# A change to a kernel

A Trainium2 kernel in raw Bass. Each change is traced through the code before it is run; then its result is given, and at the end why.

## The inputs

The reference program's inputs, by name, type and shape:

~~~text
x: float32 [8, 512, 256]
condB_tauraws: float32 [8]
cond_256: float32 [8, 64]
condB_bn2: float32 [8]
cond_1024: float32 [8, 256]
itok_B_0_2: int32 [8]
L0_cond_tau_ctx: float32 []
L0_cond_Wg: float32 [256, 512]
L0_cond_bg: float32 [256]
L0_cond_Wn1: float32 [64, 256]
L0_cond_bn1: float32 [64]
L0_cond_Wsoma: float32 [256, 256]
L0_cond_bsoma: float32 [256]
L0_cond_Wtemp: float32 [256, 256]
L0_cond_btemp: float32 [256]
L0_cond_Wout: float32 [256, 256]
L0_cond_gamma: float32 [256]
L0_cond_beta: float32 [256]
L1_cond_expert_wi: float32 [4, 256, 1024]
L1_cond_expert_wo: float32 [4, 1024, 256]
L1_cond_share_wi: float32 [3, 256, 1024]
L1_cond_share_wo: float32 [3, 1024, 256]
L1_cond_gate_vecs: float32 [3, 4]
L1_cond_gate_w1: float32 [1024, 256]
L1_cond_gate_w2: float32 [256, 4]
~~~

## The kernel

This version passes the check below. Parts that the changes do not touch are left out, as marked.

~~~python
from contextlib import ExitStack
import numpy as np
import concourse.bass as bass
from concourse import mybir
ALU = mybir.AluOpType
ACT = mybir.ActivationFunctionType
F32 = mybir.dt.float32
F32R = mybir.dt.float32r
I32 = mybir.dt.int32
AX_X = mybir.AxisListType.X
P = 128
B, T, E = 8, 512, 256
CT = E // P
D = 8
# ... lines 15 to 27 left out
LAG = 2
NU = 4
TT = T // P
LN_EPS = 1e-5
W_N1, W_N2, W_GATE, W_SUM, W_SOMA, W_TEMP, W_OUT, W_ALL = np.cumsum(
    [0, CT * P, P, CT * E, CT * E, CT * E, CT * E, CT * E]).tolist()
W_PARTS = (slice(0, W_GATE), slice(W_GATE, W_SOMA), slice(W_SOMA, W_TEMP), slice(W_TEMP, W_ALL))
(C_BG, C_BSOMA, C_BTEMP, C_GAMMA, C_BETA, C_BN1, C_BN2, C_BLEND, C_TAU, C_GV, C_ALL) = np.cumsum(
    [0, CT, CT, CT, CT, CT, 1, 1, CT * D, D + 1, TYPES * NE]).tolist()
# ... lines 37 to 96 left out
HALF = T // 2
# ... lines 98 to 114 left out
        orders = ([], [])
# ... lines 116 to 127 left out
def build(nc, x, w_ctx, params, types_row, types_all, shared_wi, shared_wo, expert_wi, expert_wo,
# ... lines 129 to 132 left out
    with ExitStack() as ctx:
        def sb(name, shape, dt=F32):
            return ctx.enter_context(nc.sbuf_tensor(name, shape, dt))
        def sem(name):
            return ctx.enter_context(nc.semaphore(name))
# ... lines 138 to 146 left out
        wc_hi = sb("wc_hi", [P, W_ALL], F32R)
        wc_lo = sb("wc_lo", [P, W_ALL], F32R)
        gw1 = sb("gw1", [P, 8, E])
        y = sb("y", [P, 5, CT, T])
        x2 = sb("x2", [P, 2, CT, T])
# ... lines 152 to 170 left out
        soma = sb("soma", [P, CT, T])
        gates = sb("gates", [P, CT, T])
        trace = sb("trace", [P, CT, T])
        modh = sb("modh", [P, T])
# ... lines 175 to 177 left out
        normed = sb("normed", [P, TT, E])
# ... lines 179 to 191 left out
        stats = sb("stats", [P, TT, 6])
        meanvar = sb("meanvar", [P, TT, 2])
# ... lines 194 to 197 left out
        ps_up = [ctx.enter_context(nc.psum_tensor(f"ps_up{i}", [P, T], F32)) for i in range(NU)]
        ps_down = [ctx.enter_context(nc.psum_tensor(f"ps_down{i}", [P, T], F32)) for i in range(CT)]
        ps_aux = [ctx.enter_context(nc.psum_tensor(f"ps_aux{i}", [P, T], F32)) for i in range(2)]
# ... lines 201 to 210 left out
        wc_ready = sems("wc_ready", len(W_PARTS))
# ... lines 212 to 282 left out
        open_modh = sem("open_modh")
# ... lines 284 to 291 left out
        open_trace = sem("open_trace")
        open_sum = sem("open_sum")
        open_part = sem("open_part")
        open_total = sem("open_total")
        open_tgate = sem("open_tgate")
        open_tsig = sem("open_tsig")
# ... lines 298 to 300 left out
        open_x1_hi = sem("open_x1_hi")
        open_soma1 = sem("open_soma1")
        open_x1_split = sem("open_x1_split")
        open_x1_done = sem("open_x1_done")
        open_out = sem("open_out")
        open_stats = sem("open_stats")
# ... lines 307 to 317 left out
        open_turned_in = sem("open_turned_in")
# ... lines 319 to 340 left out
        x1_hi, x1_lo = x1_hi_all[:, :, EDGE1:EDGE1 + T], x1_lo_all[:, :, EDGE1:EDGE1 + T]
# ... lines 342 to 346 left out
        def half(h):
            return slice(h * HALF, (h + 1) * HALF)
        def col(c, i=0):
            return par[:, c + i:c + i + 1]
# ... lines 351 to 386 left out
        def _(sp):
# ... lines 388 to 479 left out
            def beside(step, k, p):
# ... lines 481 to 486 left out
                elif step.startswith("modb"):
# ... lines 488 to 490 left out
                    if q >= 2:
                        sp.wait_ge(ema_in, (n - 1) * (2 * D) + 4 * (q - 1))
# ... lines 493 to 503 left out
                elif step == "store":
                    sp.wait_ge(mixed, f * 8 + 8)
                    sp.dma_start(out[f], x2[:, p.f_parity, :, :].rearrange("p c t -> p (c t)")).then_inc(out_stored, 16)
# ... lines 507 to 531 left out
        def _(pe):
# ... lines 533 to 536 left out
            def up_rest(ps, w_hi, parity, tokens):
                for c in range(CT):
                    mm = pe.matmul(ps, w_hi[c], x2_lo[:, parity, c, tokens], start=False, stop=c == CT - 1)
                return mm
            def up(b, at, parity, tokens=None, done=True, last=False):
# ... lines 542 to 553 left out
                ps = ps_up[at % NU][:, tokens]
                def weights(c):
                    if at >= AGAIN:
                        return [w[:, c, j * P:(j + 1) * P] for w in again_wi[u % 2]]
                    cols = slice(c * UF + j * P, c * UF + (j + 1) * P)
                    return wi_hi[:, u % 2, cols], wi_lo[:, u % 2, cols]
                for c in range(CT):
                    w_hi, w_lo = weights(c)
                    if opens and k == 0:
                        pe.wait_ge(open_x2_hi, tokens.start // HALF * CT + c + 1)
# ... lines 564 to 569 left out
                mm = up_rest(ps, [weights(c)[0] for c in range(CT)], parity, tokens)
                if done:
                    mm.then_inc(up_done, 1)
            def down(b, at, last=False):
# ... lines 574 to 583 left out
                for c in range(CT):
                    cols = slice(j * E + c * P, j * E + (c + 1) * P)
# ... lines 586 to 592 left out
                    bank = ps_down[c][:, tokens]
                    if at == LAST_SLOTS - 1 and c == 1:
                        pe.wait_ge(hid_ready, b * SLOTS + (at + 1))
                        pe.matmul(banks[0][0], banks[0][1], hid_lo[:, at % NU, tokens], start=False, stop=True)\
                            .then_inc(last_down, 1)
                        banks = []
                    if SLOTS <= at < AGAIN:
                        bank = ps_aux[1][:, c * HALF:(c + 1) * HALF]
                        start, stop = start and c == 0, stop and c == CT - 1
                    banks.append((bank, w_hi[:, cols], stop))
                    pe.matmul(bank, w_hi[:, cols], hid_hi[:, at % NU, tokens], start=start, stop=False)
                    pe.matmul(bank, w_lo[:, cols], hid_hi[:, at % NU, tokens], start=False, stop=False)
                pe.wait_ge(hid_ready, b * SLOTS + (at + 1))
                for bank, w, stop in banks:
# ... lines 607 to 612 stand in the diff
                    up(b + 1, k + LAG - SLOTS, 1 - parity)
                if b == 0 and k == 0:
                    pe.wait_ge(open_modh, 2)
                down(b, k, last)
            def modulation(ps):
                at = slice(W_N2, W_N2 + P)
                pe.matmul(ps, wc_hi[:, at], modh_hi[:, :], start=True, stop=False)
                return pe.matmul(ps, wc_hi[:, at], modh_lo[:, :], start=False, stop=True)
            def project(p, stage, terms):
                for m in range(CT):
                    if later(p.aux[m][stage]):
                        pe.wait_ge(aux_free[m], p.aux[m][stage])
                    for i, (w, xh, xl) in enumerate(terms):
                        at = slice(w + m * P, w + (m + 1) * P)
                        mm = product(ps_aux[m][:, :], wc_hi[:, at], wc_lo[:, at], xh, xl, i == 0, i == len(terms) - 1)
                    mm.then_inc(aux_ready[m], 1)
            def gate_product(ps, m, xh, xl, edge=EDGE):
                for i, (w, c, back) in enumerate(((W_SUM, 0, 0), (W_GATE, 0, 1), (W_GATE, 1, 1), (W_SUM, 1, 0))):
                    at = slice(w + c * E + m * P, w + c * E + (m + 1) * P)
                    tokens = slice(edge - back, edge - back + T)
                    mm = product(ps[:, :], wc_hi[:, at], wc_lo[:, at], xh[:, c, tokens], xl[:, c, tokens], i == 0, i == 3)
                return mm
            def beside(step, k, p):
                n, f = p.n, p.f
                x_terms = lambda w: [(w + c * E, xg_hi[:, c, :], xg_lo[:, c, :]) for c in range(CT)]
                c_terms = lambda w: [(w + c * E, ct_hi[:, c, :], ct_lo[:, c, :]) for c in range(CT)]
                if step == "soma":
                    project(p, "soma", x_terms(W_SOMA))
                elif step == "mod_hidden":
# ... lines 642 to 644 left out
                    for c in range(CT):
                        at = slice(W_N1 + c * P, W_N1 + (c + 1) * P)
                        mm = product(ps_aux[0][:, :], wc_hi[:, at], wc_lo[:, at], xg_hi[:, c, :], xg_lo[:, c, :],
                                     c == 0, c == CT - 1)
                    mm.then_inc(aux_ready[0], 1)
                elif step == "mod":
                    if n == 1:
                        pe.wait_ge(open_soma1, CT)
                    pe.wait_ge(modh_split, n)
                    if n == 1:
                        pe.wait_ge(wc_ready[0], 1)
                    if later(p.aux[1]["mod"]):
                        pe.wait_ge(aux_free[1], p.aux[1]["mod"])
                    modulation(ps_aux[1][:, :]).then_inc(aux_ready[1], 1)
                elif step == "wgate":
                    xh, xl, edge = (xg_hi_all, xg_lo_all, EDGE) if n > 1 else (x1_hi_all, x1_lo_all, EDGE1)
                    for m in range(CT):
                        if later(p.aux[m]["wgate"]):
                            pe.wait_ge(aux_free[m], p.aux[m]["wgate"])
                        gate_product(ps_aux[m], m, xh, xl, edge).then_inc(aux_ready[m], 1)
                elif step == "tgate":
                    if n == 1:
                        pe.wait_ge(wc_ready[3], 1)
                    pe.wait_ge(temp_hi_ready, n)
                    at = [[slice(W_TEMP + c * E + m * P, W_TEMP + c * E + (m + 1) * P) for c in range(CT)] for m in range(CT)]
                    for m in range(CT):
                        if later(p.aux[m]["tgate"]):
                            pe.wait_ge(aux_free[m], p.aux[m]["tgate"])
                        for c in range(CT):
                            pe.matmul(ps_aux[m][:, :], wc_hi[:, at[m][c]], ct_hi[:, c, :], start=c == 0, stop=False)
                            pe.matmul(ps_aux[m][:, :], wc_lo[:, at[m][c]], ct_hi[:, c, :], start=False, stop=False)
                    pe.wait_ge(temp_split, n)
                    for m in range(CT):
                        for c in range(CT):
                            mm = pe.matmul(ps_aux[m][:, :], wc_hi[:, at[m][c]], ct_lo[:, c, :], start=False, stop=c == CT - 1)
                        mm.then_inc(aux_ready[m], 1)
                elif step == "out":
                    pe.wait_ge(sg_hi_ready, n)
                    places = [(t, c, slice(t * P, (t + 1) * P), slice(W_OUT + c * E, W_OUT + (c + 1) * E))
                              for t in range(TT) for c in range(CT)]
                    for t, c, tok, at in places:
                        if t % 2 == 0 and c == 0 and later(p.aux[t // 2]["out"]):
                            pe.wait_ge(aux_free[t // 2], p.aux[t // 2]["out"])
                        place = ps_aux[t // 2][:, (t % 2) * E:(t % 2 + 1) * E]
                        pe.matmul(place, xg_hi[:, c, tok], wc_hi[:, at], start=t % 2 == 0 and c == 0, stop=False)
                        pe.matmul(place, xg_hi[:, c, tok], wc_lo[:, at], start=False, stop=False)
                    pe.wait_ge(sg_split, n)
                    for t, c, tok, at in places:
                        mm = pe.matmul(ps_aux[t // 2][:, (t % 2) * E:(t % 2 + 1) * E], xg_lo[:, c, tok], wc_hi[:, at],
                                       start=False, stop=t % 2 == 1 and c == CT - 1)
                        if t % 2 == 1 and c == CT - 1:
                            mm.then_inc(aux_ready[t // 2], 1)
                elif step == "turn":
                    pe.wait_ge(normed_ready, n)
                    for c in range(CT):
                        if later(p.aux[c]["turn"]):
                            pe.wait_ge(aux_free[c], p.aux[c]["turn"])
                        for t in range(TT):
                            mm = pe.transpose(ps_aux[c][:, t * P:(t + 1) * P], normed[:, t, c * P:(c + 1) * P], ident[:, :])
                        mm.then_inc(aux_ready[c], 1)
                elif step == "gate_hidden":
                    if later(p.aux[0]["gate_hidden"]):
                        pe.wait_ge(aux_free[0], p.aux[0]["gate_hidden"])
                    if final(f):
                        pe.wait_ge(gate_part, f * 8 + 8)
                        pe.matmul(ps_aux[0][:, 0:E], ones[:, :], gpart[:, :], start=True, stop=True).then_inc(aux_ready[0], 1)
                    else:
                        pe.wait_ge(gate_part_hi_ready, f + 1)
                        pe.matmul(ps_aux[0][:, 0:E], ones_r[:, :], gpart_hi, start=True, stop=False)
                        pe.wait_ge(gate_part_split, f + 1)
                        pe.matmul(ps_aux[0][:, 0:E], ones_r[:, :], gpart_lo, start=False, stop=True)\
                            .then_inc(aux_ready[0], 1)
            def context(ps, w, xh, xl, start, stop, m=0):
                at = slice(w + m * P, w + (m + 1) * P)
                return product(ps, wc_hi[:, at], wc_lo[:, at], xh, xl, start, stop)
# ... lines 720 to 734 stand in the diff
                    at = d * CT + c
                    if d == 0:
                        pe.wait_ge(open_soma0, c + 1)
                    pe.wait_ge(open_diag, at + 1)
                    pe.wait_ge(open_trace, at + 1)
                    pe.matmul(ps_down[c][:, :], diag[:, at * P:(at + 1) * P], open_traces[d % len(open_traces)][:, c, :],
                              start=(d == 0), stop=(d == SUMMED - 1)).then_inc(open_sum, 1)
            def open_somas(m):
                for c in range(CT):
                    mm = context(ps_down[m][:, :], W_SOMA + c * E, xg_hi[:, c, :], xg_lo[:, c, :], c == 0, c == CT - 1, m)
                mm.then_inc(open_soma, 1)
            def gates_back(c):
                pe.wait_ge(open_pre, CT)
                pe.wait_ge(gated_ready, c + 1)
                for t in range(TT):
                    mm = pe.transpose(ps_aux[t // 2][:, (t % 2) * E + c * P:(t % 2) * E + (c + 1) * P],
                                      gates[:, c, t * P:(t + 1) * P], ident[:, :])
                mm.then_inc(open_gates_back, 1)
            def turn_in(d):
# ... lines 754 to 756 left out
                elif d >= 3:
                    pe.wait_ge(open_trace, (d - 2 + 1) * CT)
                for t in range(TT):
                    pe.wait_ge(open_scaled, i * TT + t + 1)
                    for c in range(CT):
                        mm = pe.transpose(ps_up[(d + 1) % 2 * CT + c][:, t * P:(t + 1) * P], scaled[i % 2][:, t, c * P:(c + 1) * P],
                                          ident[:, :])
                mm.then_inc(open_turned_in, 1)
            def open_gate(h):
                for c in range(CT):
                    pe.wait_ge(open_total, h * CT + c + 1)
                    for m in range(CT):
                        mm = pe.matmul((ps_aux, ps_up)[h][m][:, half(h)], late_wc[:, c * E + m * P:c * E + (m + 1) * P],
                                       open_total_of[:, c, half(h)], start=c == 0, stop=c == CT - 1)
                        if c == CT - 1:
                            mm.then_inc(open_tgate, 1)
            def open_project(h):
# ... lines 774 to 785 stand in the diff
                    for c in range(CT):
                        mm = pe.transpose(bank[:, c * HALF + t * P:c * HALF + (t + 1) * P],
                                          normed[:, 2 * h + t, c * P:(c + 1) * P], ident[:, :])
                mm.then_inc(open_turn, 1)
            def opening():
                pe.wait_ge(ones_ready, 1)
                fill("x")
                pe.wait_ge(wc_loaded[0], 16)
                pe.wait_ge(x_loaded[0], 16)
                for c in range(CT):
                    mm = pe.matmul(ps_up[0][:, :], raw_wc[:, W_N1 + c * P:W_N1 + (c + 1) * P], x_of(0)[:, c, :], start=c == 0,
                                   stop=c == CT - 1)
                mm.then_inc(open_hidden, 1)
                for i, (w, c, back) in enumerate(((W_SUM, 0, 0), (W_GATE, 0, 1), (W_GATE, 1, 1), (W_SUM, 1, 0))):
                    pe.wait_ge(open_weights, 1 + back)
                    mm = pe.matmul(ps_aux[0][:, back:T], raw_wc[:, w + c * E:w + c * E + P], x_of(0)[:, c, 0:T - back],
                                   start=i == 0, stop=i == 3)
                mm.then_inc(open_wgate, 1)
                pe.wait_ge(open_modh, 1)
                pe.matmul(ps_up[1][:, :], raw_wc[0:H1, W_N2:W_N2 + P], modh[0:H1, :], start=True, stop=True).then_inc(open_mod, 1)
                pe.wait_ge(x_ready, 1)
                pe.wait_ge(wc_ready[1], 1)
                gate_product(ps_aux[1], 1, xg_hi_all, xg_lo_all).then_inc(open_wgate, 1)
                pe.wait_ge(open_select, OPEN_SPREAD)
                pe.wait_ge(mod_ready, 1)
                for d in range(OPEN_SPREAD):
                    pe.matmul(ps_up[d][:, :], select[:, d, :], mod[:, :], start=True, stop=True).then_inc(open_spread, 1)
                pe.wait_ge(ident_loaded, 16)
                for t in range(TT):
                    mm = pe.matmul(ps_up[1][:, t * D:(t + 1) * D], mod[:, t * P:(t + 1) * P], ident[0:D, 0:D], start=True,
                                   stop=True)
                mm.then_inc(open_modt_sum, 1)
                pe.wait_ge(wc_ready[2], 1)
                gates_back(0)
                open_somas(0)
                gates_back(1)
                open_somas(1)
                turn_in(1)
                turn_in(2)
                trace_sum(0)
                for d in range(1, 4):
                    turn_in(d + 2)
                    trace_sum(d)
                turn_in(6)
                turn_in(7)
                for d in range(4, SUMMED):
# ... lines 832 to 851 stand in the diff
            drive("tensor", mixture, beside)
        @block.scalar
        def _(act):
            def hi(out_ap, in_ap):
                return act.activation(out_ap, in_ap, ACT.Copy)
            def both(t):
                return t[:, :, :]
            def wi_round(u):
                act.wait_ge(wi_loaded[u % 2], 16 * (u // 2 + 1))
                if u > 1:
                    act.wait_ge(up_done, (u - 1) * UT)
# ... lines 863 to 872 left out
            def late_weights_round():
                act.wait_ge(wc_loaded[3], 16)
                hi(wc_hi[:, W_PARTS[3]], late_wc).then_inc(wc_hi_ready, 1)
            def tile_round(j):
                act.wait_ge(ex_loaded[j % 2], 16 * (j // 2 + 1))
                if j == 1:
                    act.wait_ge(wc_ready[3], 1)
                hi(ex[:, j % 2, 0, :].bitcast(F32R), ex[:, j % 2, 1, :]).then_inc(ex_hi_ready, 1)
            def relu(b, k, last=False):
                tokens = slot_of(k, last)[1]
                act.wait_ge(up_done, b * SLOTS + (k + 1))
                if later(b * SLOTS + (k + 1 - NU)):
                    act.wait_ge(down_done, b * SLOTS + (k + 1 - NU))
                act.activation(hid_hi[:, k % NU, tokens], ps_up[k % NU][:, tokens], ACT.Relu).then_inc(hid_hi_ready, 1)
            def read_out(b, ffn, parity):
# ... lines 888 to 893 left out
                for c in range(CT):
                    scale = wa_now[:, 0:1] if ffn == NS else 1.0
                    act.activation(y[:, y_at((ffn + 1) % (NS + 1), parity), c, tokens], ps_down[c][:, tokens], ACT.Copy, scale=scale)\
                        .then_inc(y_ready, 1)
            def mixture(b, k, parity, last):
                if k % TPF == 0 and 0 < k < SLOTS:
                    read_out(b, k // TPF - 1, parity)
                if k + LAG < (LAST_SLOTS if last else SLOTS):
                    relu(b, k + LAG, last)
                elif not last:
                    relu(b + 1, k + LAG - SLOTS)
# ... lines 905 to 913 left out
            def beside(step, k, p):
# ... lines 915 to 918 left out
                elif step == "soma":
                    for c in range(CT):
                        act.wait_ge(aux_ready[c], p.aux[c]["soma"] + 1)
                        act.activation(soma[:, c, :], ps_aux[c][:, :], ACT.Gelu, bias=col(C_BSOMA, c))\
                            .then_inc(aux_free[c], 1)
                elif step == "mod_hidden":
                    act.wait_ge(aux_ready[0], p.aux[0]["mod_hidden"] + 1)
                    act.activation(modh[:, :], ps_aux[0][:, :], ACT.Gelu, bias=col(C_BN1)).then_inc(aux_free[0], 1)
                    act.wait_ge(aux_free[0], p.aux[0]["mod_hidden"] + 1)
                    hi(modh_hi[:, :], modh[:, :]).then_inc(modh_hi_ready, 1)
                elif step == "mod":
# ... lines 930 to 933 left out
                    act.activation(mod[:, :], mod[:, :], ACT.Copy, bias=0.5).then_inc(mod_ready, 1)
                elif step == "wgate":
                    for c in range(CT):
                        act.wait_ge(aux_free[c], p.aux[c]["wgate"] + 1)
                        act.activation(gates[:, c, :], gates[:, c, :], ACT.Sigmoid, bias=col(C_BG, c)).then_inc(wgate_ready, 1)
# ... lines 939 to 943 left out
                elif step == "temp_hi":
                    act.wait_ge(ema_sum, (n - 1) * (2 * D) + 2 * D)
                    hi(both(ct_hi), both(temporal)).then_inc(temp_hi_ready, 1)
                elif step == "sg_hi":
                    act.wait_ge(sg_ready, (n - 1) * 2 + 2)
                    hi(both(xg_hi), both(gates)).then_inc(sg_hi_ready, 1)
                elif step == "ln_sqrt":
                    act.wait_ge(meanvar_ready, n)
                    act.activation(std[:, :], meanvar[:, :, 1], ACT.Sqrt, bias=eps[:, :]).then_inc(std_ready, 1)
                elif step == "turn":
                    if later((n - 1) * 16):
                        act.wait_ge(out_stored, (n - 1) * 16)
                    for c in range(CT):
                        act.wait_ge(aux_ready[c], p.aux[c]["turn"] + 1)
                        act.activation(x2[:, p.n_parity, c, :], ps_aux[c][:, :], ACT.Identity, bias=col(C_BETA, c),
                                       scale=col(C_GAMMA, c)).then_inc(aux_free[c], 1)
                elif step == "x2_hi":
                    act.wait_ge(x2_ready, n * 2 + 2)
                    hi(both(x2_hi[:, p.n_parity, :, :]), both(x2[:, p.n_parity, :, :])).then_inc(x2_hi_ready, 1)
# ... lines 963 to 965 left out
                elif step == "gate_exp":
                    act.wait_ge(gate_max, f + 1)
                    act.activation(gsig[:, :], logits[:, :], ACT.Sigmoid, bias=gmax[:, :]).then_inc(gate_sig, 1)
            def fetch_table(function):
                act.activation(warmth[:, :], eps[:, :], function).then_inc(warm, 1)
            def opening():
                act.wait_ge(par_loaded, 16)
                act.activation(alpha[:, :], par[:, C_TAU:C_TAU + D + 1], ACT.Exp).then_inc(alpha_exp, 1)
                act.wait_ge(consts_ready, 1)
                for c in range(CT):
                    act.activation(blend_w[:, c, :], par[:, C_BLEND + c * D:C_BLEND + (c + 1) * D], ACT.Exp,
                                   bias=soft[:, c:c + 1], accum_out=soft[:, 2 + c:3 + c]).then_inc(alpha_exp, 1)
                for t in range(TYPES):
                    act.activation(pairs[:, t, :], par[:, C_GV + t * NE:C_GV + (t + 1) * NE], ACT.Exp,
                                   bias=soft[:, 4 + t:5 + t], scale=10.0, accum_out=soft[:, 7 + t:8 + t])\
# ... lines 981 to 985 left out
                act.activation(modh[:, :], ps_up[0][:, :], ACT.Gelu, bias=col(C_BN1)).then_inc(open_modh, 1)
                act.wait_ge(open_weights, 2 * CT)
                for at in (slice(W_SUM, W_SOMA), slice(W_GATE, W_SUM)):
                    hi(wc_hi[:, at], raw_wc[:, at]).then_inc(wc_hi_ready, 1)
                act.wait_ge(wc_loaded[0], 16)
                hi(wc_hi[:, W_PARTS[0]], raw_wc[:, W_PARTS[0]]).then_inc(wc_hi_ready, 1)
# ... lines 992 to 994 left out
                hi(wc_hi[:, W_PARTS[2]], raw_wc[:, W_PARTS[2]]).then_inc(wc_hi_ready, 1)
# ... lines 996 to 1003 left out
                act.activation(mod[:, :], ps_up[1][0:D, :], ACT.Sigmoid, bias=par[0:D, C_BN2:C_BN2 + 1]).then_inc(mod_ready, 1)
                act.wait_ge(open_pre, 1)
                act.activation(gates[:, 0, :], gates[:, 0, :], ACT.Sigmoid, bias=col(C_BG, 0)).then_inc(open_wsig, 1)
# ... lines 1007 to 1009 left out
                act.activation(gates[:, 1, :], gates[:, 1, :], ACT.Sigmoid, bias=col(C_BG, 1)).then_inc(open_wsig, 1)
                def open_soma_out(c):
                    act.wait_ge(open_soma, c + 1)
                    act.activation(soma[:, c, :], ps_down[c][:, :], ACT.Gelu, bias=col(C_BSOMA, c)).then_inc(open_soma0, 1)
                def next_x_round():
                    act.wait_ge(x_loaded[1], 16)
                    hi(both(x1_hi), both(x_of(1))).then_inc(open_x1_hi, 1)
                def scale_gates(d):
# ... lines 1018 to 1022 left out
                    for t in range(TT):
                        act.activation(scaled[i % 2][:, t, :], ps_aux[t // 2][:, (t % 2) * E:(t % 2 + 1) * E], ACT.Copy,
                                       scale=modt[:, t, d:d + 1]).then_inc(open_scaled, 1)
                act.wait_ge(open_modt_sum, 1)
                act.activation(modt[:, :, :].rearrange("p t d -> p (t d)"), ps_up[1][:, 0:TT * D], ACT.Copy, bias=0.5)\
                    .then_inc(open_modt, 1)
                act.wait_ge(warm, 2)
                fetch_table(ACT.Gelu)
# ... lines 1031 to 1034 left out
                for d in range(3, D):
# ... lines 1036 to 1042 left out
                def base(c):
                    act.activation(x2[:, 0, c, :], x_of(0)[:, c, :], ACT.Identity, bias=col(C_BETA, c)).then_inc(open_base, 1)
                def open_temporal_gate(h):
                    for m in range(CT):
                        act.wait_ge(open_tgate, h * CT + m + 1)
                        act.activation(gates[:, m, half(h)], (ps_aux, ps_up)[h][m][:, half(h)], ACT.Sigmoid, bias=col(C_BTEMP, m))\
                            .then_inc(open_tsig, 1)
                def open_root(h):
                    act.wait_ge(open_meanvar, h + 1)
                    act.activation(std[:, 2 * h:2 * h + 2], meanvar[:, 2 * h:2 * h + 2, 1], ACT.Sqrt, bias=eps[:, :])\
                        .then_inc(open_std, 1)
                def x2_round(h):
                    for c in range(CT):
                        act.wait_ge((open_resid, x2_ready)[c], h + 1)
                        hi(x2_hi[:, 0, c, half(h)], x2[:, 0, c, half(h)]).then_inc(open_x2_hi, 1)
                open_temporal_gate(0)
                base(0)
                open_temporal_gate(1)
                act.wait_ge(warm, 4)
                fetch_table(ACT.Sqrt)
                open_root(0)
                base(1)
                open_root(1)
                x2_round(0)
# ... lines 1067 to 1079 stand in the diff
            drive("scalar", mixture, beside)
        @block.vector
        def _(dve):
            def lo(out_ap, in_ap, hi_ap):
                return dve.tensor_tensor(out_ap, in_ap, f32(hi_ap), ALU.subtract)
            def both(t):
                return t[:, :, :]
            def relu_lo(b, k, last=False):
                tokens = slot_of(k, last)[1]
                dve.wait_ge(hid_hi_ready, b * SLOTS + (k + 1))
                dve.scalar_tensor_tensor(hid_lo[:, k % NU, tokens], ps_up[k % NU][:, tokens], 0.0, f32(hid_hi[:, k % NU, tokens]),
# ... lines 1091 to 1100 left out
            def add_expert_b(b, tokens, done, tiles=range(CT)):
                dve.wait_ge(down_done, b * SLOTS + SLOTS)
                dve.wait_ge(y_ready, b * 8 + 8)
                for c in tiles:
                    dve.scalar_tensor_tensor(y[:, 0, c, tokens], ps_down[c][:, tokens], wa_now[:, 1:2], y[:, 0, c, tokens],
# ... lines 1106 to 1120 left out
            def mixture(b, k, parity, last):
                if k == 0 and b > 0:
                    add_expert_b(b - 1, slice(0, T), experts_ready)
                if k + LAG < (LAST_SLOTS if last else SLOTS):
                    relu_lo(b, k + LAG, last)
                elif not last:
                    relu_lo(b + 1, k + LAG - SLOTS)
# ... lines 1128 to 1137 left out
            def mix(f, parity, i):
# ... lines 1139 to 1141 left out
                for c in range(CT):
                    if at:
                        dve.wait_ge(mixed, f * 8 + (2 * at - 1 + c))
                    dve.scalar_tensor_tensor(x2[:, parity, c, :], y[:, y_at(i, parity), c, :], g[:, i:i + 1], x2[:, parity, c, :],
# ... lines 1146 to 1176 left out
            def ema_scan(n, d, c):
                dve.wait_ge(ema_in, (n - 1) * (2 * D) + (2 * d + 1 + c))
# ... lines 1179 to 1181 left out
            def beside(step, k, p):
# ... lines 1183 to 1186 left out
                elif step == "wgate_scan":
                    for c in range(CT):
                        dve.wait_ge(aux_ready[c], p.aux[c]["wgate"] + 1)
                        gate_scan(c).then_inc(aux_free[c], 1)
                        if n == 1 and c == 0:
                            dve.wait_ge(wc_hi_ready, 5)
                            lo(wc_lo[:, W_PARTS[3]], late_wc, wc_hi[:, W_PARTS[3]]).then_inc(wc_ready[3], 1)
                elif step == "mod_hidden_lo":
                    dve.wait_ge(modh_hi_ready, n)
                    lo(modh_lo[:, :], modh[:, :], modh_hi[:, :]).then_inc(modh_split, 1)
                elif step == "gated":
                    for c in range(CT):
                        dve.wait_ge(wgate_ready, (n - 1) * 2 + c + 1)
                        dve.tensor_tensor(gates[:, c, :], gates[:, c, :], x_of(n)[:, c, :], ALU.mult).then_inc(gated_ready, 1)
                elif step.startswith("ema_in"):
# ... lines 1202 to 1206 left out
                    for c in range(CT):
                        if d:
                            dve.wait_ge(ema_sum, (n - 1) * (2 * D) + (2 * d - 1 + c))
                        dve.scalar_tensor_tensor(trace_of(d)[:, c, :], modb[:, d // 2 % 2, d % 2, :], blend_w[:, c, d:d + 1],
                                                 gates[:, c, :], ALU.mult, ALU.mult).then_inc(ema_in, 1)
                    ema_scan(n, d, 0)
                elif step.startswith("ema_out"):
                    d = int(step[-1])
                    ema_scan(n, d, 1)
                    if d:
                        for c in range(CT):
                            dve.wait_ge(ema_trace, (n - 1) * (2 * D - 2) + (2 * d - 1 + c))
# ... lines 1219 to 1222 left out
                elif step == "sg":
                    for c in range(CT):
                        dve.wait_ge(aux_free[c], p.aux[c]["tgate"] + 1)
                        dve.tensor_tensor(gates[:, c, :], gates[:, c, :], soma[:, c, :], ALU.mult).then_inc(sg_ready, 1)
                elif step == "sg_lo":
                    dve.wait_ge(sg_hi_ready, n)
                    lo(both(xg_lo), both(gates), both(xg_hi)).then_inc(sg_split, 1)
                elif step == "ln_stats":
                    for t in range(TT):
                        dve.wait_ge(aux_ready[t // 2], p.aux[t // 2]["out"] + 1)
                        dve.bn_stats(stats[:, t, :], ps_aux[t // 2][:, (t % 2) * E:(t % 2 + 1) * E]).then_inc(stats_ready, 1)
# ... lines 1234 to 1351 left out
            def open_gated(c):
                dve.wait_ge(open_wsig, c + 1)
                dve.tensor_tensor(gates[:, c, :], gates[:, c, :], x_of(0)[:, c, :], ALU.mult).then_inc(gated_ready, 1)
            def open_input(d, c):
                dve.wait_ge(open_spread, d + 1)
                modulation = ps_up[d][:, :]
                dve.wait_ge(gated_ready, c + 1)
                dve.scalar_tensor_tensor(open_traces[d % len(open_traces)][:, c, :], modulation, 0.5, gates[:, c, :],
                                         ALU.add, ALU.mult).then_inc(open_in_dve, 1)
            def open_scan(d, c, tokens=slice(0, T)):
# ... lines 1362 to 1365 left out
                else:
                    dve.wait_ge(open_turned_in, d - OPEN_SPREAD + 1)
                    into = ps_up[(d + 1) % 2 * CT + c][:, tokens]
                first = 0.0
                if tokens.start:
                    dve.wait_ge(open_trace, d * CT + c + 1)
                    first = buf[:, c, tokens.start - 1:tokens.start]
                dve.tensor_tensor_scan(buf[:, c, tokens], alpha[:, d:d + 1].broadcast_to([P, tokens.stop - tokens.start]), into,
                                       first, ALU.mult, ALU.add).then_inc(open_trace, 1)
            def open_total_add(h, c):
                dve.wait_ge(blend_ready, CT)
                dve.wait_ge(open_sum, (SUMMED - 1) * CT + c + 1)
                dve.wait_ge(open_trace, SUMMED * CT + c + 1)
                dve.scalar_tensor_tensor(open_total_of[:, c, half(h)], open_traces[SUMMED % len(open_traces)][:, c, half(h)],
                                         blend_w[:, c, SUMMED:SUMMED + 1], ps_down[c][:, half(h)], ALU.mult, ALU.add)\
                    .then_inc(open_part, 1)
            def open_total_end(h, c):
                d = D - 1
                dve.wait_ge(open_trace, d * CT + h * CT + c + 1)
                dve.wait_ge(open_part, h * CT + c + 1)
                dve.scalar_tensor_tensor(open_total_of[:, c, half(h)], open_traces[d % len(open_traces)][:, c, half(h)],
                                         blend_w[:, c, d:d + 1], open_total_of[:, c, half(h)], ALU.mult, ALU.add)\
                    .then_inc(open_total, 1)
            def open_somatic(h, c):
                dve.wait_ge(open_tsig, h * CT + c + 1)
                dve.tensor_tensor(gates[:, c, half(h)], gates[:, c, half(h)], soma[:, c, half(h)], ALU.mult).then_inc(open_sg, 1)
# ... lines 1392 to 1398 stand in the diff
                last.then_inc(open_meanvar, 1)
            def open_norm_out(h, between=None):
                dve.wait_ge(open_std, h + 1)
                dve.reciprocal(rstd[:, 2 * h:2 * h + 2], std[:, 2 * h:2 * h + 2]).then_inc(open_rstd, 1)
                dve.wait_ge(open_meanvar, h + 1)
                dve.wait_ge(open_rstd, h + 1)
                for t in range(2):
# ... lines 1406 to 1418 stand in the diff
                dve.wait_ge(open_x2_hi, (h + 1) * CT)
                return lo(x2_lo[:, 0, :, half(h)], x2[:, 0, :, half(h)], x2_hi[:, 0, :, half(h)])
            def opening():
                maxima_and_decays()
                blend_weights()
                dve.wait_ge(wc_loaded[1], 16)
                to_x, to_ctx = slice(W_GATE, W_SUM), slice(W_SUM, W_SOMA)
                for m in range(CT):
                    of_x, of_ctx = (raw_wc[:, at].rearrange("p (c e) -> p c e", c=CT)[:, :, m * P:(m + 1) * P]
                                    for at in (to_x, to_ctx))
                    dve.tensor_tensor(of_ctx, of_x, of_ctx, ALU.add).then_inc(open_weights, 1)
                    dve.tensor_scalar(of_x, of_x, alpha[:, D:D + 1], -1.0, ALU.mult, ALU.mult).then_inc(open_weights, 1)
                dve.wait_ge(x_hi_ready, 1)
                lo(both(xg_lo), both(x_of(0)), both(xg_hi)).then_inc(x_ready, 1)
                for i, at in enumerate((to_ctx, to_x)):
                    dve.wait_ge(wc_hi_ready, 1 + i)
                    last = lo(wc_lo[:, at], raw_wc[:, at], wc_hi[:, at])
                last.then_inc(wc_ready[1], 1)
                dve.wait_ge(ident_loaded, 16)
                for d in range(OPEN_SPREAD):
                    dve.tensor_scalar(select[:, d, :], ones[0:D, :], ident[0:D, d:d + 1], None, ALU.mult)\
# ... lines 1440 to 1443 left out
                lo(wc_lo[:, W_PARTS[2]], raw_wc[:, W_PARTS[2]], wc_hi[:, W_PARTS[2]]).then_inc(wc_ready[2], 1)
                open_gated(0)
                lo(wc_lo[:, 0:W_N2], raw_wc[:, 0:W_N2], wc_hi[:, 0:W_N2])
                at = slice(W_N2, W_N2 + P)
                lo(wc_hi[H1:P, at], raw_wc[H1:P, at], wc_hi[H1:P, at]).then_inc(wc_ready[0], 1)
# ... lines 1449 to 1455 left out
                for d in range(1, D - 1):
                    for c in range(CT):
                        open_scan(d, c)
                open_scan(D - 1, 0, half(0))
                open_scan(D - 1, 1, half(0))
# ... lines 1461 to 1464 left out
                for c in range(CT):
                    open_scan(D - 1, c, half(1))
# ... lines 1467 to 1472 left out
                dve.wait_ge(open_x1_hi, 1)
                lo(x1_lo, x_of(1), x1_hi).then_inc(open_x1_split, 1)
# ... lines 1475 to 1489 left out
            lo(modh_lo[:, :], modh[:, :], modh_hi[:, :]).then_inc(modh_split, 1)
# ... lines 1491 to 1497 left out
        def _(pool):
# ... lines 1499 to 1514 left out
            pool.wait_ge(open_trace, 2 * CT)
# ... lines 1516 to 1575 left out
~~~

## The check

Each version is built for the chip and then run in the instruction-level simulator with its race detector on. The run must end, and the outputs must be finite and agree with the reference within bounds. A version can fail by a data race, a semaphore race, a deadlock, NaN or inf, wrong values, a read of memory that it has not written, or a refusal by the build. The simulator fills memory that was never written with NaN and refuses most reads of bytes that still belong to an earlier tile. The race detector takes semaphore waits and drains, with what follows from them, as order. Queue order serves between TensorE's matmuls and transposes, except in the row-tile case below; on another engine it does not order a compute instruction's write after an earlier compute instruction's read, whatever the distance. It also counts as data races, when nothing orders them, two engines on one PSUM bank and 32-partition quadrant, reads included; two matmuls from different row tiles of one tiling mode into one bank and quadrant; and two Pool instructions in which different Q7 cores both read or both write the same 16 partitions, the cores being counted from each operand's start partition. A wait on an engine's compute instruction covers its earlier compute instructions. Most reads of SBUF or PSUM bytes last written under another tensor's name are refused, padding included.

## Change 1, to the kernel above

~~~diff
--- before.py
+++ after.py
@@ -607,6 +607,8 @@
                     mm = pe.matmul(bank, w, hid_lo[:, at % NU, tokens], start=False, stop=stop)
                 mm.then_inc(down_done, 1)
             def mixture(b, k, parity, last):
+                if b == 0 and k + LAG == NU - 1:
+                    pe.wait_ge(open_soma1, 1)
                 if k + LAG < (LAST_SLOTS if last else SLOTS):
                     up(b, k + LAG, parity, last=last)
                 elif not last:
@@ -720,15 +722,16 @@
             def fill(place, bank=ps_down[0]):
                 for _ in range(FILLERS[place]):
                     pe.matmul(bank[:, 0:P], ones[:, :], ones[:, :], start=True, stop=True)
-            def next_x_terms(bank, w, m):
+            def next_x_high(bank, w, m):
+                for c in range(CT):
+                    at = slice(w + c * (P if w == W_N1 else E) + m * P, w + c * (P if w == W_N1 else E) + (m + 1) * P)
+                    pe.matmul(bank[:, :], wc_hi[:, at], x1_hi[:, c, :], start=c == 0, stop=False)
+                    pe.matmul(bank[:, :], wc_lo[:, at], x1_hi[:, c, :], start=False, stop=False)
+            def next_x_low(bank, w, m):
                 pe.wait_ge(open_x1_split, 1)
-                if w == W_N1:
-                    pe.wait_ge(open_total, 2 * CT)
-                else:
-                    pe.wait_ge(open_tsig, m + 1)
-                stride = P if w == W_N1 else E
-                for c in range(CT):
-                    mm = context(bank[:, :], w + c * stride, x1_hi[:, c, :], x1_lo[:, c, :], c == 0, c == CT - 1, m)
+                for c in range(CT):
+                    at = slice(w + c * (P if w == W_N1 else E) + m * P, w + c * (P if w == W_N1 else E) + (m + 1) * P)
+                    mm = pe.matmul(bank[:, :], wc_hi[:, at], x1_lo[:, c, :], start=False, stop=c == CT - 1)
                 return mm
             def trace_sum(d, tiles=range(CT)):
                 for c in tiles:
@@ -774,12 +777,12 @@
                 for c in range(CT):
                     pe.wait_ge(open_sg, h * CT + c + 1)
                     for t in range(2):
-                        mm = pe.matmul(ps_up[2 + h][:, t * E:(t + 1) * E], gates[:, c, (2 * h + t) * P:(2 * h + t + 1) * P],
+                        mm = pe.matmul((ps_up[2], ps_down[1])[h][:, t * E:(t + 1) * E], gates[:, c, (2 * h + t) * P:(2 * h + t + 1) * P],
                                        late_wc[:, CT * E + c * E:CT * E + (c + 1) * E], start=c == 0 and t == 0,
                                        stop=c == CT - 1 and t == 1)
                 mm.then_inc(open_out, 1)
             def open_turn_back(h):
-                bank = (ps_down[0], ps_up[2])[h]
+                bank = (ps_aux[0], ps_up[2])[h]
                 pe.wait_ge(open_total, 2 * CT)
                 for t in range(2):
                     pe.wait_ge(open_normed, 2 * h + t + 1)
@@ -832,20 +835,27 @@
                     trace_sum(d)
                 pe.wait_ge(ident_loaded, 16)
                 pe.wait_ge(wc_loaded[3], 16)
+                pe.wait_ge(open_x1_hi, 1)
+                next_x_high(ps_up[3], W_SOMA, 0)
                 open_gate(0)
+                pe.wait_ge(wc_ready[0], 1)
+                pe.wait_ge(open_part, CT + 1)
+                next_x_high(ps_down[0], W_N1, 0)
                 open_gate(1)
                 open_project(0)
                 open_project(1)
-                next_x_terms(ps_aux[0], W_SOMA, 0).then_inc(open_x1_done, 1)
+                pe.wait_ge(open_tsig, CT)
+                next_x_high(ps_aux[1], W_SOMA, 1)
+                next_x_low(ps_aux[1], W_SOMA, 1).then_inc(open_x1_done, 1)
                 open_turn_back(0)
-                next_x_terms(ps_down[1], W_N1, 0).then_inc(open_x1_done, 1)
+                next_x_low(ps_up[3], W_SOMA, 0).then_inc(open_x1_done, 1)
+                next_x_low(ps_down[0], W_N1, 0).then_inc(open_x1_done, 1)
                 for k in range(LAG):
                     up(0, k, 0, half(0), done=False)
                 pe.wait_ge(open_x2_split, 1)
                 for k in range(LAG):
                     up_rest(ps_up[k][:, half(0)], [wi_hi[:, 0, c * UF + k * P:c * UF + (k + 1) * P] for c in range(CT)], 0, half(0))
                 open_turn_back(1)
-                next_x_terms(ps_aux[1], W_SOMA, 1).then_inc(open_x1_done, 1)
                 for k in range(LAG):
                     up(0, k, 0, half(1), done=True)
             opening()
@@ -1067,13 +1077,12 @@
                 act.wait_ge(warm, 5)
                 fetch_table(ACT.Gelu)
                 x2_round(1)
-                act.wait_ge(open_x1_done, 2)
-                act.activation(modh[:, :], ps_down[1][:, :], ACT.Gelu, bias=col(C_BN1)).then_inc(open_modh, 1)
+                act.wait_ge(open_x1_done, 3)
+                act.activation(modh[:, :], ps_down[0][:, :], ACT.Gelu, bias=col(C_BN1)).then_inc(open_modh, 1)
                 act.wait_ge(open_modh, 2)
                 hi(modh_hi[:, :], modh[:, :]).then_inc(modh_hi_ready, 1)
                 for c in range(CT):
-                    act.wait_ge(open_x1_done, (1, 3)[c])
-                    act.activation(soma[:, c, :], ps_aux[c][:, :], ACT.Gelu, bias=col(C_BSOMA, c)).then_inc(open_soma1, 1)
+                    act.activation(soma[:, c, :], (ps_up[3], ps_aux[1])[c][:, :], ACT.Gelu, bias=col(C_BSOMA, c)).then_inc(open_soma1, 1)
             opening()
             relu(0, 0)
             relu(0, 1)
@@ -1392,7 +1401,7 @@
             def open_norm_in(h):
                 dve.wait_ge(open_out, h + 1)
                 for t in range(2):
-                    dve.bn_stats(stats[:, 2 * h + t, :], ps_up[2 + h][:, t * E:(t + 1) * E]).then_inc(open_stats, 1)
+                    dve.bn_stats(stats[:, 2 * h + t, :], (ps_up[2], ps_down[1])[h][:, t * E:(t + 1) * E]).then_inc(open_stats, 1)
                 for t in range(2):
                     dve.wait_ge(open_stats, 2 * h + t + 1)
                     last = dve.bn_aggr(meanvar[:, 2 * h + t, :], stats[:, 2 * h + t, :])
@@ -1406,13 +1415,13 @@
                     if t == 1 and between:
                         between(0).then_inc(open_x2_split, 1)
                     at = 2 * h + t
-                    dve.tensor_scalar(normed[:, at, :], ps_up[2 + h][:, t * E:(t + 1) * E], meanvar[:, at, 0:1],
+                    dve.tensor_scalar(normed[:, at, :], (ps_up[2], ps_down[1])[h][:, t * E:(t + 1) * E], meanvar[:, at, 0:1],
                                       rstd[:, at:at + 1], ALU.subtract, ALU.mult).then_inc(open_normed, 1)
             def open_residual(h):
                 dve.wait_ge(open_turn, h + 1)
                 for c in range(CT):
                     dve.wait_ge(open_base, c + 1)
-                    dve.scalar_tensor_tensor(x2[:, 0, c, half(h)], (ps_down[0], ps_up[2])[h][:, c * HALF:(c + 1) * HALF],
+                    dve.scalar_tensor_tensor(x2[:, 0, c, half(h)], (ps_aux[0], ps_up[2])[h][:, c * HALF:(c + 1) * HALF],
                                              col(C_GAMMA, c), x2[:, 0, c, half(h)], ALU.mult, ALU.add)\
                         .then_inc((open_resid, x2_ready)[c], 1)
             def open_x2_lo(h):
~~~

### Trace

1. The diff, in order.
 - PE `mixture`: at b=0, k+LAG=3 it adds `pe.wait_ge(open_soma1, 1)`.
 - `next_x_terms` splits into `next_x_high` (wc_hi and wc_lo against x1_hi, no waits inside) and `next_x_low` (waits `open_x1_split`). The waits on `open_total` and `open_tsig` go.
 - `open_project(1)`: output moves from ps_up[3] to ps_down[1].
 - `open_turn_back(0)`: bank moves from ps_down[0] to ps_aux[0].
 - PE opening: next-x SOMA 0 goes to ps_up[3] before `open_gate(0)`, N1 to ps_down[0] before `open_gate(1)`, SOMA 1 to ps_aux[1] after the projects. The `open_x1_done` order changes.
 - ACT: waits `open_x1_done` 3, reads ps_down[0], ps_up[3], ps_aux[1].
 - DVE: bn_stats and normalisation of h=1 read ps_down[1]; residual h=0 reads ps_aux[0].

2. The mixture wait. With LAG=2 and NU=4 it fires at k=1, before `up(0, 3)` writes ps_up[3]. The reader is ACT's gelu of soma c=0, whose `then_inc(open_soma1, 1)` is the first increment. ACT reaches it after `open_x1_done` 3 and `x2_round(1)`. All PE work these need stands in PE's `opening()`, so there is no cycle, and the overwrite of ps_up[3] is ordered.

3. Operands of the split. For W_N1 the stride is P, otherwise E, as in the old `stride`. High gives start at c=0 and never stop; low gives start=False throughout and stop at c=1. The sum hi·hi + lo·hi + hi·lo matches the three-product form used by `tgate`. The PSUM page of the Trainium skill says that a first matmul clears the written bits of its whole bank on the quadrants it writes, so a group split in time needs no other first matmul in its bank and quadrants between its parts. Values stand.

4. ps_down[1] for project 1. The earlier reader is `open_total_add(h, 1)`. `open_project(1)` waits `open_sg` 3 and 4, and `open_gate(1)` waited `open_total` 4, which follows `open_part` 4. Afterwards DVE reads ps_down[1] in bn_stats and tensor_scalar; `open_turn_back(1)` waits `open_normed` 4 before any `down(0, 0)`. Closed on both sides.

5. ps_aux[0] for turn_back 0. Earlier reader: ACT `open_temporal_gate(0)`, first half; `open_project(0)` waits `open_sg`, which waits `open_tsig`. Later reader: DVE residual h=0. The up matmuls of half 0 wait `open_x2_hi` 1 and 2, which follow `open_resid` and `x2_ready` at 1, so later ps_aux[0] writes come after both reads.

6. ps_aux[1] for SOMA 1. `pe.wait_ge(open_tsig, CT)` covers ACT's read of m=1, h=0. The other half was last read by scale_gates, whose results the turns already awaited. Later, `mod` at n=1 waits `open_soma1` 2.

7. ps_down[0] for N1. The readers are `open_total_add(0, 0)` and `(1, 0)`. `open_total_end` waits `open_part` at h*CT+c+1, so (1,0) is count 3, and `pe.wait_ge(open_part, CT + 1)` is exactly 3. trace_sum's own writes are TensorE writes in queue order. `wc_ready[0]` comes from DVE before its scans, so the weights are written. ACT's gelu reads ps_down[0] after `open_x1_done` 3, and PE waits `open_modh` 2 before `down(0, 0)`. Closed.

8. ps_up[3] for SOMA 0: who last read it, and does PE know that the read is over? `turn_in(d)` writes `ps_up[(d + 1) % 2 * CT + c]`:
 - d=1: banks 0, 1
 - d=2: banks 2, 3
 - d=6: (7%2)*2 = 2, so banks 2, 3
 - d=7: banks 0, 1

 The consumer on DVE is `open_scan(d, c)` with `into = ps_up[(d + 1) % 2 * CT + c]`, so `open_scan(6, 1)` reads ps_up[3]. With two increments per d, that scan completes `open_trace` at 14.

9. What has PE waited for by `next_x_high(ps_up[3], W_SOMA, 0)`? `turn_in(7)` waits `(7 - 2 + 1) * CT` = 12. SUMMED follows from `open_total_add` (trace SUMMED) and `open_total_end` (trace D-1 = 7): the rest is 0..5, so SUMMED = 6. The last trace_sum, d=5, waits `at + 1` = 11 and 12. Count 12 is the end of `open_scan(5, 1)`; scans 6 of both tiles are still open. Next come `ident_loaded`, `wc_loaded[3]` (both DMA) and `open_x1_hi`.

10. Does `open_x1_hi` carry the order? ACT's `next_x_round` shows `act.wait_ge(x_loaded[1], 16)` and then the copy into x1_hi; neither involves scan 6. Its call sits in the unprinted ACT lines before the temporal gate. Whether a wait on `open_trace` 14 stands there cannot be seen; the ACT work shown around it scales gates and feeds turn-ins, which needs no scan result of d=6.

11. The wait that closed it before. ps_up[3] used to be first written by `open_project(1)`, behind `open_total` and `open_sg`, which follow all scans. The new write stands ahead of `open_gate(0)`, whose first `open_total` wait would have sufficed, since `open_total_end(0, 0)` waits `open_trace` 15. So TensorE may overwrite ps_up[3] while the Vector engine scans it. The PSUM page says that TensorE and VectorE on the same bank and quadrant together collide; here the bytes are also the same.

12. ACT's new reads: all three banks are complete at `open_x1_done` 3, its increments being in PE order. The soma rewrite comes after `open_sg` 4, through PE. Nothing else opens.

13. Forecast. The new reuses of ps_down and ps_aux close on printed lines, and no cycle appears. The fault that stands is the write of ps_up[3] behind `open_trace` 12 where 14 is needed, unless the unseen ACT lines order it. A detector that follows waits would report an unordered PE write against a DVE read: a data race.

Verdict before the run: it fails with a data race (chance of passing: 27 in 100).

### Result

The version failed with a data race.

~~~text
PsumBankConflict: PSUM bank conflict (core 0): PE WRITE(ps_up3) and the earlier DVE READ(ps_up3) both use PSUM bank 3, partitions 0-31, and nothing orders them: the earlier instruction is DVE instruction #45 and engine PE is only synchronized with DVE instructions through #43.
Prior Instruction I-8518 : DVE TensorScalarPtr wait:S[open_turned_in]>=6 out=[dt.float32@y_set+3584:[[5120, 128], [1, 512]]] in=[dt.float32@alpha_set+6:[[9, 128], [0, 512]], 0, dt.float32@ps_up3_set:[[512, 128], [1, 512]]] op0=AluOpType.mult reverse0=False op1=AluOpType.add reverse1=False apply_transpose=False is_tensor_scalar_addr=False is_scalar_tensor_tensor=True is_tensor_tensor_scan=True negate_second_output=False  update:S[open_trace]++1
Current Instruction I-999 :  PE Matmult wait:S[open_x1_hi]>=1 out=[dt.float32@ps_up3_set:[[512, 128], [1, 512]]] in=[dt.float32r@x2_hi_all_set+1040:[[2080, 128], [1, 512]], dt.float32r@wc_hi_set+1408:[[2944, 128], [1, 128]]] start_tensor_calc=True stop_tensor_calc=False tile_size=(128, 128) tile_position=(0, 0) 
~~~

## Trying a fix

Steps 8 and 9 found this. The message's DVE instruction #45, with `open_turned_in` 6, is `open_scan(6, 1)`, reading ps_up3; its increment takes `open_trace` to 14. PE's SOMA matmul, `next_x_high(ps_up[3], W_SOMA, 0)`, is synchronized only through #43, count 12.

~~~diff
--- before.py
+++ after.py
@@ -837,4 +837,5 @@
                 pe.wait_ge(wc_loaded[3], 16)
                 pe.wait_ge(open_x1_hi, 1)
+                pe.wait_ge(open_trace, (D - 1) * CT)
                 next_x_high(ps_up[3], W_SOMA, 0)
                 open_gate(0)
~~~

The wait for 7 * 2 = 14 puts both scans of d=6 before the first write to ps_up[3]. Those scans need turn-ins that PE issued earlier, and `open_gate(0)` already needs count 15, so no cycle appears. The other moved banks have printed waits. The remaining risk is a second conflict hidden behind this one, likely in left-out DVE or ACT order around `open_part` or the moved ps_down and ps_aux banks. Chance of passing: 86 in 100.

The patched version passed the check.

The pass confirms that the wait orders the scan before the new write and that the other moved banks raise nothing in this check; the patched version was not run on a chip. The patch cures the fault: 14 is the count that the last reader itself raises, so no order is added beyond need. It keeps all three split groups, and the first still stands ahead of `open_gate(0)`, which needs 15. The second conflict that the forecast named as the remaining risk did not appear.

## Why change 1 failed

The deciding rule is the check's own: two engines on one PSUM bank and quadrant, reads included, need a wait between them. Before the change the next write of ps_up[3] after `turn_in(6)` was in `open_project(1)`, behind `open_total` and `open_sg`. The PSUM page of the Trainium skill calls a TensorE write beside a VectorE read of one bank and quadrant a hardware error, in which the reader mostly gets wrong data.

On a chip. A run could give wrong values where the two overlap (not run); here the same bytes are also overwritten.

The trace in hindsight. The forecast was right, by the real cause. Steps 8 and 9 decided it, and both hold when recounted. Step 9's SUMMED = 6 was inferred, its definition being left out; the repair's count does not depend on it. Step 10 left open whether unprinted ACT lines ordered `open_x1_hi` after the scan; the failing run settles that they did not. Step 3's account of the split groups was not tested by that run; the patched version keeps those groups in the same order and passed with its values within bounds.

To carry over. When a matmul into a reused PSUM bank is moved earlier, find the bank's last reader by its index arithmetic and compare the semaphore count that reader raises with the highest count the writing engine has waited for at the new place, directly or through what another wait implies.
